# Transformer decoder layer with attention, context mixing and routed experts

A Trainium2 kernel in raw Bass, and a series of changes to it. Each change is traced through the code, then its result is given.

The kernel runs one decoder layer over 16 batches of 128 positions, with a separate instruction program for each engine inside one block. A slot loop from `FIRST_SLOT` to `LAST_SLOT` interleaves the projections by `group`, the scores and weighted values, the per-batch `chain` steps, the gate logits and the routing, and products share the PSUM buffers `pM`, `pX`, `pS`, `pT` and `pO`. The feed-forward part then works through 16 shared tiles and 39 routed tiles, and the routed results go through `ys` in DRAM and come back as the two halves of `Y`. The vector engine adds these halves and the shared result into `S`, which reuses `PT`, the normalisation statistics follow, and the normalised rows go to `Z`, which reuses `X`, and then to `out`. All order between engines, and most order between dependent instructions of one engine, comes from counting semaphores.

## The inputs

The reference program's inputs, by name, type and shape:

~~~text
x: float32 [16, 128, 128]
ctx_1024: float32 [16, 120, 128]
L0_attn_wq_c: float32 [128]
L0_attn_wq_b: float32 [128]
L0_attn_wk_c: float32 [128]
L0_attn_wk_b: float32 [128]
L0_attn_wv_c: float32 [128]
L0_attn_wv_b: float32 [128]
L0_attn_wo_c: float32 [128]
L0_attn_wo_b: float32 [128]
L0_xattn_w_sim: float32 [384]
L0_xattn_b_sim: float32 [1]
L0_xattn_W_qv: float32 [512, 128]
L0_xattn_b_qv: float32 [128]
L0_ffn_gate_w: float32 [8, 128]
L0_ffn_gate_b: float32 [8]
L0_ffn_w1: float32 [8, 128, 512]
L0_ffn_b1: float32 [8, 512]
L0_ffn_w3: float32 [8, 128, 512]
L0_ffn_b3: float32 [8, 512]
L0_ffn_w2: float32 [8, 256, 128]
L0_ffn_b2: float32 [8, 128]
L0_ffn_sw1: float32 [128, 512]
L0_ffn_sb1: float32 [512]
L0_ffn_sw3: float32 [128, 512]
L0_ffn_sb3: float32 [512]
L0_ffn_sw2: float32 [256, 128]
L0_ffn_sb2: float32 [128]
~~~

## The kernel

This version passes the check below. Parts that the changes do not touch are left out, as marked.

~~~python
from contextlib import ExitStack
import numpy as np
import concourse.bass as bass
from concourse import mybir
F32 = mybir.dt.float32
F32R = mybir.dt.float32r
BF16 = mybir.dt.bfloat16
I32 = mybir.dt.int32
ALU = mybir.AluOpType
ACT = mybir.ActivationFunctionType
AX = mybir.AxisListType
P = 128
B = 16
D = 128
NC = 120
H, HD = 16, 8
E = 8
I2, I = 512, 256
G4 = 4
NG = B // G4
U = 4
HG = H // U
RQ = 3 * HD
RM = RQ + 2
SCALE = float(HD) ** -0.5
EPS = 1e-5
ALPHA, LIMIT = 1.702, 7.0
BIG = 1e30
NA = 16
NR = (2 * B * P + E * (P - 1)) // P
NT = NR + B
BROWS = ((E + 1) * I2 // P, (E + 1) * I2 // P, (E + 1) * D // P)
LEAD = 6
GROUP_STEPS = {-4: 0, -3: 1, 0: 2}
FIRST_SLOT, LAST_SLOT = -G4 * U - 4, 72
EARLY = (7,)
MIDDLE = (5, 6)
PREP_SLOT = -11
LOOP = NA + 4
ROUTE = 7
PAIRS = (NR - 5) // 2
QUADS = (NR - 7) // 4
XW = D + 2
CAP = B * P + P
DUMMY = E * CAP
TOKENS = B * P
SMALL = 10
COUNT_STEP, ROUTE_STEPS = 7, 10
ROUTE_SLOT = 25
SCATTER_SLOT = ROUTE_SLOT + ROUTE_STEPS
FFN_SLOT = 67
def decoder_layer(nc, x, ctx_1024, wq_c, wq_b, wk_c, wk_b, wv_c, wv_b, wo_c, wo_b, w_sim, b_sim, W_qv, b_qv,
                  gate_w, gate_b, w1, b1, w3, b3, w2, b2, sw1, sb1, sw3, sb3, sw2, sb2, out):
    circ_scr = nc.dram_tensor("circ_scr", (4, P, 2 * D), F32)
    bias_scr = nc.dram_tensor("bias_scr", (3, sum(BROWS), P), BF16)
    parts_scr = nc.dram_tensor("parts_scr", (NG, 2, H, 3, HD, G4 * P), F32)
    xs = nc.dram_tensor("xs", (DUMMY + P, XW), F32)
    ys = nc.dram_tensor("ys", (2 * TOKENS + P, D), F32)
    ctx = ExitStack()
    with ctx:
        def sb(name, shape, dt=F32):
            return ctx.enter_context(nc.sbuf_tensor(name, shape, dt))
        def ps(name, shape):
            return ctx.enter_context(nc.psum_tensor(name, shape, F32))
        def sem(name):
            return ctx.enter_context(nc.semaphore(name))
        ident = sb("ident", [P, P])
        before = sb("before", [P, P])
        ones = sb("ones", [P, P])
        bias_rows = sb("bias_rows", [9, 3, P], BF16)
        head_ones = sb("head_ones", [P, U, 32])
        neg_half = sb("neg_half", [P, 1])
        iota8 = sb("iota8", [P, E])
        iota_t = sb("iota_t", [1, NR])
        iota_rows = sb("iota_rows", [1, NR])
        region = sb("region", [P, E])
        zero = sb("zero", [P, 1])
        dest = sb("dest", [P, 2, B])
        pad_row = sb("pad_row", [P, XW])
        circ = sb("circ", [P, 4, D])
        qk_bias = sb("qk_bias", [P, 2])
        bv_row = sb("bv_row", [P, D])
        bo_row = sb("bo_row", [P, D])
        bqv_row = sb("bqv_row", [P, D])
        gateb_row = sb("gateb_row", [P, E])
        ctx_sb = sb("ctx_sb", [NC, B, D])
# ... lines 87 to 100 left out
        X = sb("X", [P, B, D])
        X2 = sb("X2", [P, B, XW])
        X2T = sb("X2T", [P, 2, P])
        XT = sb("XT", [P, 2, G4 * P])
# ... lines 105 to 111 left out
        PT = sb("PT", [P, 4, HG * P])
# ... lines 113 to 118 left out
        XB = sb("XB", [P, 2, D])
        R = sb("R", [P, 2, D])
# ... lines 121 to 136 left out
        A = sb("A", [P, 2, NC])
        AT = sb("AT", [NC, 2, P])
# ... lines 139 to 173 left out
        XR = sb("XR", [P, 2, XW])
        row_dest = sb("row_dest", [P, 4], I32)
        row_weight = sb("row_weight", [P, 4])
        XH = sb("XH", [P, 2, 3 * P])
# ... lines 178 to 182 left out
        YO = sb("YO", [P, 2, D])
        Z = X
        Y = [t[:].bitcast(F32).rearrange("p k j (c n) -> p (k j c) n", n=D) for t in (Qst, Kst)]
        S = PT
# ... lines 187 to 242 left out
        gwT_ps, gwT_sb = sem("gwT_ps"), sem("gwT_sb")
        cT_ps, cT_sb, sr_sb, row_ps, row_sb = (sem(n) for n in ("cT_ps", "cT_sb", "sr_sb", "row_ps", "row_sb"))
        bias_step = sem("bias_step")
        w2_half = sem("w2_half")
        lg_ps, lg_sb, rt, rlog_sb, rexp_sb, picked, cnt_ps, cnt_sb, slots_sb, tab_sb, pad_sb, marked = (
            sem(n) for n in ("lg_ps", "lg_sb", "rt", "rlog_sb", "rexp_sb", "picked", "cnt_ps", "cnt_sb", "slots_sb", "tab_sb", "pad_sb", "marked"))
        t_ps, xh_sb, a_ps, b_ps, up1_sb, prod_sb = (sem(n) for n in ("t_ps", "xh_sb", "a_ps", "b_ps", "up1_sb", "prod_sb"))
        g_sb, l_sb, th_sb, gt_sb, h_sb, y_ps, y_sb = (sem(n) for n in ("g_sb", "l_sb", "th_sb", "gt_sb", "h_sb", "y_ps", "y_sb"))
        meta_sb = sem("meta_sb")
        f1_sb, f2_sb, f3_sb, fs_sb, fm_sb, fv_sb, fr_sb, fo_sb, fo2_sb = (
            sem(n) for n in ("f1_sb", "f2_sb", "f3_sb", "fs_sb", "fm_sb", "fv_sb", "fr_sb", "fo_sb", "fo2_sb"))
        block = ctx.enter_context(nc.Block())
        def chain_steps(n):
            t, j = n // U, n % U
            found = [(t - 2, 4 + j)] + ([(t - 3, 8)] if j == 0 else [])
            if j:
                found.append((t - 1, j))
            return [(b, k) for b, k in found if 0 <= b < B]
        def group_step(n):
            for g in range(NG):
                if n - G4 * U * (g - 1) in GROUP_STEPS:
                    return g, GROUP_STEPS[n - G4 * U * (g - 1)]
            return None
        def logit_bank(b):
            return pM[:, 0:E] if b < B - 2 else pX[:, b % 2, 0:E]
        def count_bank(g):
            return pM[:, 0:2 * G4 * E] if g < NG - 1 else pX[:, 1, 0:2 * G4 * E]
        def shared_batch(pos):
            return pos if pos < NA else pos - NR
        def qcols(b):
            return slice((b % G4) * P, (b % G4 + 1) * P)
        @block.sync
        def _(sp):
# ... lines 276 to 407 left out
            for par in range(2):
                sp.wait_ge(s_ysc[par], 16 * ((NR - 1 - par) // 2 + 1))
            for g in range(NG):
                for k in range(2):
                    sp.dma_start(Y[k][:, g * G4:(g + 1) * G4, :],
                                 ys.ap()[k * TOKENS + g * G4 * P:k * TOKENS + (g + 1) * G4 * P, :].rearrange(
                                     "(b s) d -> s b d", s=P)).then_inc(s_y[g], 16)
            for g in range(NG):
                sp.wait_ge(fo_sb, g + 1)
                if g == NG - 1:
                    sp.wait_ge(fo2_sb, 1)
                sp.dma_start(out[g * G4:(g + 1) * G4].rearrange("b s d -> s b d"), Z[:, g * G4:(g + 1) * G4, :]).then_inc(s_out, 16)
            sp.wait_ge(s_out, 16 * NG)
        @block.gpsimd
        def _(pool):
            pool.memset(ident[:], 0.0).then_inc(c_ident, 1)
            pool.memset(ones[:], 1.0)
            pool.memset(pad_row[:], 0.0).then_inc(c_zero, 1)
            pool.wait_ge(c_ident, 1)
            pool.affine_select(out=ident[:], in_=ident[:], compare_op=ALU.not_equal, fill=1.0, base=0,
                               pattern=[[-1, P]], channel_multiplier=1).then_inc(c_ident, 1)
            pool.memset(Kst[:].bitcast(F32), 1.0)
            pool.memset(Qst[:].bitcast(F32), 0.0).then_inc(c_pool, 1)
# ... lines 431 to 437 left out
            pool.affine_select(out=bias_rows[:], in_=bias_rows[:], compare_op=ALU.is_ge, fill=0.0, base=0,
                               pattern=[[-3, 3], [0, P]], channel_multiplier=1).then_inc(c_bias, 1)
            pool.wait_ge(c_bias, 3)
            pool.affine_select(out=bias_rows[:], in_=bias_rows[:], compare_op=ALU.is_ge, fill=0.0, base=2,
                               pattern=[[3, 3], [0, P]], channel_multiplier=-1).then_inc(c_bias, 1)
            pool.wait_ge(c_pool, 3)
            for j in range(U):
                pool.memset(head_ones[:, j, HD * j:HD * (j + 1)], 1.0)
            pool.wait_ge(c_zero, 1)
            pool.affine_select(out=before[:], in_=ones[:], compare_op=ALU.is_gt, fill=0.0, base=0,
                               pattern=[[1, P]], channel_multiplier=-1)
            pool.iota(iota8[:], [[1, E]], base=-E, channel_multiplier=0, allow_small_or_imprecise_dtypes=True)
            pool.iota(iota_t[:], [[1, NR]], base=0, channel_multiplier=0, allow_small_or_imprecise_dtypes=True)
            pool.iota(iota_rows[:], [[P, NR]], base=0, channel_multiplier=0, allow_small_or_imprecise_dtypes=True)
            pool.iota(region[:], [[CAP, E]], base=0, channel_multiplier=0, allow_small_or_imprecise_dtypes=True)
            pool.iota(dest[:], [[TOKENS, 2], [P, B]], base=0, channel_multiplier=1, allow_small_or_imprecise_dtypes=True)
            pool.iota(pad_row[:, D:D + 1], [[0, 1]], base=2 * TOKENS, channel_multiplier=1, allow_small_or_imprecise_dtypes=True)
            pool.memset(expert_of[:], E).then_inc(c_pool, 1)
            def root(ag, ve, rs, mv, out_ve, out_rs, b):
                p = b % 2
                pool.wait_ge(ag, b + 1)
                pool.tensor_scalar(out_ve[:, p:p + 1], mv[:, p, 1:2], EPS, None, ALU.add).then_inc(ve, 1)
                pool.wait_ge(ve, b + 1)
                pool.tensor_tensor(out_rs[:, p:p + 1], out_ve[:, p:p + 1], neg_half[:], ALU.pow).then_inc(rs, 1)
            def mark(g, k):
# ... lines 463 to 478 left out
            for n in range(FIRST_SLOT, LAST_SLOT + 1):
                for b, k in chain_steps(n):
# ... lines 481 to 486 left out
                    elif k == 5:
                        pool.wait_ge(hq_sb, b + 1)
                        pool.tensor_tensor(hq_x[:, p, :], X1T[:, p, :], hqT[:, p, :], ALU.mult).then_inc(hqx_sb, 1)
                    elif k == 7:
                        root(mv2_sb, ve2_sb, rs2_sb, meanvar2, vareps2, rstd2, b)
# ... lines 492 to 503 left out
                if n >= 14 and n % 4 == 2 and (n - 14) // 4 <= E:
                    e = (n - 14) // 4
                    pool.wait_ge(s_w[e], 48)
                    pool.tensor_scalar(W2[:, e * I:(e + 1) * I], W2[:, e * I:(e + 1) * I], 0.5, None, ALU.mult).then_inc(w2_half, 1)
                if n == 10:
                    pool.wait_ge(s_biasf, 96)
# ... lines 510 to 519 left out
            def add_shared(g):
                pos = G4 * (g + 1) - 1
                pool.wait_ge(y_sb, (pos if pos < NA else NR + pos) + 1)
                pool.tensor_tensor(Z[:, g * G4:(g + 1) * G4, :], Z[:, g * G4:(g + 1) * G4, :], X2[:, g * G4:(g + 1) * G4, 0:D],
                                   ALU.add).then_inc(f1_sb, 1)
            for g in range((NA - 2) // G4):
                add_shared(g)
# ... lines 527 to 554 left out
            for g in range(NG):
                here = slice(g * G4, (g + 1) * G4)
                mean, var = (meanvar3[:, here, i:i + 1].rearrange("p b o -> p (b o)") for i in range(2))
                pool.wait_ge(fm_sb, G4 * (g + 1))
                pool.tensor_scalar(vareps3[:, here], var, EPS, None, ALU.add).then_inc(fv_sb, 1)
                pool.tensor_scalar(shift3[:, here], mean, -1.0, None, ALU.mult).then_inc(fv_sb, 1)
                pool.wait_ge(fv_sb, 2 * g + 1)
                pool.tensor_tensor(rstd3[:, here], vareps3[:, here], neg_half[:].to_broadcast([P, G4]), ALU.pow).then_inc(fr_sb, 1)
                pool.wait_ge(fr_sb, 2 * g + 1)
                pool.wait_ge(fv_sb, 2 * g + 2)
                pool.tensor_tensor(shift3[:, here], shift3[:, here], rstd3[:, here], ALU.mult).then_inc(fr_sb, 1)
        @block.scalar
        def _(act):
            def context(q):
                act.wait_ge(cT_ps, q + 1)
                act.wait_ge(sr_sb, q + 1)
                act.copy(ctxT[:], pX[:, 1, 0:4 * NC]).then_inc(cT_sb, 1)
                act.wait_ge(row_ps, q + 1)
                act.activation(sim_row[32 * q:32 * q + 1, :], pX[32 * q:32 * q + 1, 0, 0:4 * NC], ACT.Identity,
                               bias=bsim[32 * q:32 * q + 1, :], scale=1.0).then_inc(row_sb, 1)
            def group(g, k):
                if k == 0:
                    act.wait_ge(xT_ps, g + 1)
                    if g >= 2:
                        act.wait_ge(v_ps, G4 * (g - 1))
                    act.copy(XT[:, g % 2, :], pM[:]).then_inc(xT_sb, 1)
                else:
                    i = k - 1
                    if g == 0 and k == 1:
                        act.wait_ge(s_qkb, 32)
                    act.wait_ge(qk_ps, 2 * g + i + 1)
                    if g:
                        act.wait_ge(s_parts[i][g - 1], 48)
                    act.activation(qk_hi[:, i, :], pM[:], ACT.Identity, bias=qk_bias[:, i:i + 1],
                                   scale=1.0).then_inc(hi_sb, 1)
            def exps(u):
                act.wait_ge(sT_ps, u + 1)
                if u >= 4:
                    act.wait_ge(pv_ps, u - 3)
                act.activation(PT[:, u % 4, :], pT[:, u % 2, :], ACT.Exp, scale=SCALE).then_inc(p_sb, 1)
            def chain(b, k):
                p = b % 2
                if k == 2:
                    act.wait_ge(x1T_ps, b + 1)
                    act.copy(X1T[:, p, :], pX[:, p, 0:P]).then_inc(x1T_sb, 1)
                elif k == 3:
                    act.wait_ge(nm_sb, b + 1)
                    act.activation(Aexp[:, p, :], pX[:, p, 0:NC], ACT.Exp, bias=neg_rowmax[:, p:p + 1], scale=1.0,
                                   accum_out=Asum[:, p:p + 1]).then_inc(ae_sb, 1)
                elif k == 4:
                    act.wait_ge(top_sb, b + 1)
                    act.activation(batt[:, p, :], pX[0:1, p, P:2 * P], ACT.Exp, bias=top[:, p:p + 1], scale=-1.0,
                                   accum_out=batt_sum[:, p:p + 1]).then_inc(be_sb, 1)
                    act.copy(AT[:, p, :], pX[0:NC, p, 0:P]).then_inc(aT_sb, 1)
                elif k == 5:
                    act.wait_ge(hq_ps, b + 1)
                    act.copy(batt_col[:, p:p + 1], pX[:, p, P:P + 1])
                    act.copy(hqT[:, p, :], pX[:, p, 0:P]).then_inc(hq_sb, 1)
                elif k == 6:
                    act.wait_ge(hc_ps, b + 1)
                    act.copy(hc[:, p:p + 1], pX[:, p, 0:1]).then_inc(hc_sb, 1)
                elif k == 8:
                    act.wait_ge(x2T_ps, b + 1)
                    act.copy(X2T[:, p, :], pX[:, p, 0:P]).then_inc(x2T_sb, 1)
            def copy_logits(b):
                act.wait_ge(lg_ps, b + 1)
                act.copy(logit[:, b, :], logit_bank(b)).then_inc(lg_sb, 1)
            def front(n):
                early = [c for c in chain_steps(n) if c[1] in EARLY]
                late = [c for c in chain_steps(n) if c[1] not in EARLY]
                if n >= -2 and n % U == 2 and (n + 2) // U < B:
                    b = (n + 2) // U
                    act.wait_ge(mxT_ps, b + 1)
                    if b >= 2:
                        act.wait_ge(s_maxrow[b % 2], 2 * 16 * (b // 2))
                    act.copy(maxT[:, b % 2, :], pM[0:2 * H, 0:P]).then_inc(mxT_sb, 1)
                for b, k in early:
                    chain(b, k)
                if 0 <= n < U * B:
                    exps(n)
                for b, k in late:
                    chain(b, k)
                if n % U == 1 and 0 <= (n - 13) // U < B:
                    copy_logits((n - 13) // U)
                if group_step(n):
                    group(*group_step(n))
            def tile(m, p, ring, stored, first=False, tanh=True, up=True, y=True):
                act.wait_ge(t_ps, m + 2)
                if first:
                    act.copy(XH[:, p, 2 * P:3 * P], pO[:, 2 * P:3 * P]).then_inc(xh_sb, 1)
                else:
                    act.copy(XH[:, p, :], pO[:, 0:3 * P]).then_inc(xh_sb, 1)
                if tanh:
                    act.wait_ge(g_sb, m)
                    act.activation(th[:, 1 - p, :], gclip[:, 1 - p, :], ACT.Tanh, scale=ALPHA / 2).then_inc(th_sb, 1)
                if up:
                    act.wait_ge(a_ps, m + 1)
                    act.copy(up1[:, p, :], pS[:, p, :]).then_inc(up1_sb, 1)
                if y:
                    act.wait_ge(y_ps, m - 1)
                    if ring is None:
                        act.copy(Z[:, shared_batch(m - 2), :], pM[:, 0:D]).then_inc(y_sb, 1)
                    else:
                        act.wait_ge(meta_sb, m - 1 - NA)
                        if stored is not None:
                            act.wait_ge(s_ysc[p], 16 * stored)
                        act.mul(YO[:, p, :], pM[:, 0:D], row_weight[:, ring:ring + 1]).then_inc(y_sb, 1)
            def tile_static(m):
                i = m - 2 - NA
                routed = 0 <= i < NR
                tile(m, m % 2, i % 4 if routed else None, i // 2 if routed and i >= 2 else None, first=m < 2, tanh=1 <= m <= NT,
                     up=0 <= m < NT, y=m >= 2)
            def route_exp(g):
                act.wait_ge(rlog_sb, g + 1)
                act.activation(rexp[:], logit[:, g * G4:(g + 1) * G4, :], ACT.Exp).then_inc(rexp_sb, 1)
            act.wait_ge(c_ident, 2)
            act.copy(ident_r[:], ident[:]).then_inc(c_identr, 1)
            for n in range(FIRST_SLOT, LAST_SLOT + 1):
                if n == PREP_SLOT:
                    act.wait_ge(gwT_ps, 1)
                    act.copy(gwT[:], pX[:, 0, 0:E]).then_inc(gwT_sb, 1)
                    for q in range(4):
                        context(q)
                front(n)
                for g in range(NG - 1):
                    if n == G4 * U * g + ROUTE_SLOT:
                        route_exp(g)
                if n >= FFN_SLOT - 1:
                    tile_static(n - FFN_SLOT)
            copy_logits(B - 1)
            for m in range(LAST_SLOT - FFN_SLOT + 1, LOOP):
                if m == ROUTE:
                    route_exp(NG - 1)
                tile_static(m)
            with act.Fori(0, QUADS) as q:
                for u in range(4):
                    tile(q * 4 + (LOOP + u), u % 2, (2 + u) % 4, q * 2 + (1 + u // 2))
            for m in range(LOOP + 4 * QUADS, NT + 2):
                tile_static(m)
            for g in range(NG):
                act.wait_ge(fr_sb, 2 * (g + 1))
                for b in range(g * G4, min((g + 1) * G4, B - 2)):
                    ins = act.activation(Z[:, b, :], S[:, g, (b % G4) * D:(b % G4 + 1) * D], ACT.Identity, bias=shift3[:, b:b + 1],
                                         scale=rstd3[:, b:b + 1])
                ins.then_inc(fo_sb, 1)
        @block.vector
        def _(dve):
            def context(q):
                dve.wait_ge(cT_ps, q + 1)
                dve.tensor_scalar(sim_rhs[:, 4 * q:4 * q + 4, :], pX[:, 1, 0:4 * NC].rearrange("p (b j) -> p b j", b=4),
                                  wsim[:, 2:3], wsim[:, 0:1], ALU.mult, ALU.add).then_inc(sr_sb, 1)
            def group(g, k):
                if k:
                    i = k - 1
                    dve.wait_ge(hi_sb, 2 * g + i + 1)
                    dve.scalar_tensor_tensor(out=qk_lo[:, i, :], in0=pM[:], scalar=qk_bias[:, i:i + 1],
                                             in1=qk_hi[:, i, :].bitcast(F32), op0=ALU.add, op1=ALU.subtract).then_inc(lo_sb, 1)
            def values(b):
                dve.wait_ge(v_ps, b + 1)
                if b == 0:
                    dve.wait_ge(c_v, 1)
                if b >= 2:
                    dve.wait_ge(pv_ps, U * (b - 1))
                to = bass.AP(Vz, (b % 2) * HG * U * 32, [[2 * HG * U * 32, P], [U * 32, HG], [32 + HD, U], [1, HD]])
                dve.tensor_tensor(to, pM[:, 0:D].rearrange("p (g j d) -> p g j d", g=HG, j=U),
                                  bv_row[:].rearrange("p (g j d) -> p g j d", g=HG, j=U), ALU.add).then_inc(v_sb, 1)
# ... lines 721 to 737 left out
            def attention_out(b):
                p = b % 2
                dve.wait_ge(inv_sb, b + 1)
                dve.tensor_tensor(attnT[:, p, :], pO[:, 0:P], inv_den[:, p, :], ALU.mult).then_inc(attn_sb, 1)
            def norm_stats(b, src, st, mv, s_src, s_st, s_mv):
                p = b % 2
# ... lines 744 to 747 left out
            def chain_a(b, k):
# ... lines 749 to 758 left out
                elif k == 4:
                    dve.wait_ge(aT_ps, b + 1)
                    dve.tensor_reduce(out=top[:, p:p + 1], in_=pX[0:1, p, P:2 * P], axis=AX.X, op=ALU.min).then_inc(top_sb, 1)
                elif k == 6:
                    dve.wait_ge(hc_sb, b + 1)
                    dve.scalar_tensor_tensor(out=wx[:, p, :], in0=wqv[:, 3, :], scalar=hc[:, p:p + 1], in1=wqv[:, 0, :],
                                             op0=ALU.mult, op1=ALU.add).then_inc(wx_sb, 1)
                elif k == 7:
                    dve.wait_ge(x2_ps, b + 1)
# ... lines 768 to 770 left out
            def chain_b(b, k):
                p = b % 2
                if k == 1:
                    dve.wait_ge(rs_sb, b + 1)
                    dve.tensor_scalar(X1[:, p, :], R[:, p, :], meanvar[:, p, 0:1], rstd[:, p:p + 1], ALU.subtract,
                                      ALU.mult).then_inc(x1_sb, 1)
                elif k == 3:
                    dve.wait_ge(ae_sb, b + 1)
                    dve.reciprocal(Ainv[:, p:p + 1], Asum[:, p:p + 1]).then_inc(ai_sb, 1)
                    dve.wait_ge(ai_sb, b + 1)
                    dve.tensor_scalar(A[:, p, :], Aexp[:, p, :], Ainv[:, p:p + 1], None, ALU.mult).then_inc(a_sb, 1)
                elif k == 7:
                    dve.wait_ge(rs2_sb, b + 1)
                    dve.tensor_scalar(X2[:, b, 0:D], R2[:, p, :], meanvar2[:, p, 0:1], rstd2[:, p:p + 1], ALU.subtract,
                                      ALU.mult).then_inc(x2_sb, 1)
            def front(n):
                steps = chain_steps(n)
# ... lines 788 to 809 left out
            def tile(i, p):
                dve.wait_ge(b_ps, i + 1)
                dve.wait_ge(up1_sb, i + 1)
                dve.tensor_tensor(prod[:, p, :], pT[:, p, :], up1[:, p, :], ALU.mult).then_inc(prod_sb, 1)
                dve.wait_ge(prod_sb, i + 1)
                dve.tensor_scalar(gclip[:, p, :], prod[:, p, 0:I2:2], LIMIT, None, ALU.min).then_inc(g_sb, 1)
                dve.tensor_scalar(lclip[:, p, :], prod[:, p, 1:I2:2], LIMIT, -LIMIT, ALU.min, ALU.max).then_inc(l_sb, 1)
                dve.wait_ge(th_sb, i + 1)
                dve.scalar_tensor_tensor(out=gate[:, p, :], in0=th[:, p, :], scalar=1.0, in1=gclip[:, p, :], op0=ALU.add,
                                         op1=ALU.mult).then_inc(gt_sb, 1)
                dve.wait_ge(l_sb, i + 1)
                dve.wait_ge(gt_sb, i + 1)
                dve.scalar_tensor_tensor(out=hid[:, p, :], in0=lclip[:, p, :], scalar=1.0, in1=gate[:, p, :], op0=ALU.add,
                                         op1=ALU.mult).then_inc(h_sb, 1)
# ... lines 824 to 834 left out
            def largest(g):
                dve.wait_ge(lg_sb, G4 * (g + 1))
                if g:
                    dve.wait_ge(rexp_sb, g)
                here = logit[:, g * G4:(g + 1) * G4, :]
                link(dve.tensor_reduce(out=rtop[:], in_=here, axis=AX.X, op=ALU.max))
                dve.tensor_tensor(here, here, over_e(rtop), ALU.subtract).then_inc(rlog_sb, 1)
            def choose_a(src):
                link(dve.tensor_reduce(out=rtop[:], in_=src[:], axis=AX.X, op=ALU.max))
# ... lines 844 to 859 left out
            def first_rows(g):
                bank = count_bank(g).rearrange("p (k b e) -> p k b e", k=2, b=G4)
                link(dve.tensor_copy(first_row[:, 0, :], region[:] if g == 0 else first_row[:, G4, :]))
                dve.wait_ge(cnt_ps, g + 1)
                for c in range(G4):
                    link(dve.tensor_tensor(first_row[:, c + 1, :], first_row[:, c, :], bank[:, 1, c, :], ALU.add))
                dve.tensor_tensor(cand[:], bank[:, 0], first_row[:, 0:G4, :], ALU.add).then_inc(cnt_sb, 1)
            def choice_rows(g):
                dve.wait_ge(cnt_sb, g + 1)
                link(dve.tensor_tensor(picked_of[:], pick[:], over_k(cand), ALU.mult))
                link(dve.tensor_reduce(out=slot_f[:], in_=picked_of[:], axis=AX.X, op=ALU.add))
                dve.tensor_copy(slot[:, :, g * G4:(g + 1) * G4], slot_f[:]).then_inc(slots_sb, 1)
# ... lines 872 to 883 left out
            def tile_table():
# ... lines 885 to 890 left out
                link(dve.tensor_tensor(row_f[:], row_f[:], iota_rows[:], ALU.add))
                dve.tensor_scalar(row_of[:], row_f[:], float(DUMMY), None, ALU.min).then_inc(tab_sb, 1)
            def routing(g, k):
                if k == 0:
# ... lines 895 to 905 left out
                elif k == 5:
                    choose_b(1)
                    dve.tensor_tensor(both[:], pick[:, 0], pick[:, 1], ALU.add).then_inc(picked, 1)
                elif k == 6:
                    weights(g)
                elif k == COUNT_STEP:
                    first_rows(g)
                elif k == COUNT_STEP + 1:
                    choice_rows(g)
            def sum_choices(g):
                here = slice(g * G4, (g + 1) * G4)
                dve.wait_ge(s_y[g], 32)
                dve.tensor_tensor(S[:, g, :].rearrange("p (b d) -> p b d", b=G4), Y[0][:, here, :], Y[1][:, here, :],
                                  ALU.add).then_inc(f2_sb, 1)
            def final_sums(g):
                here = slice(g * G4, (g + 1) * G4)
                sums = S[:, g, :].rearrange("p (b d) -> p b d", b=G4)
                dve.wait_ge(f2_sb, g + 1)
                dve.wait_ge(f1_sb, g + 1)
                dve.tensor_tensor(sums, sums, Z[:, here, :], ALU.add).then_inc(f3_sb, 1)
                dve.wait_ge(f3_sb, g + 1)
                for c in range(G4):
                    dve.bn_stats(stats3[:, g * G4 + c, :], sums[:, c, :]).then_inc(fs_sb, 1)
                if g + 1 < NG:
                    sum_choices(g + 1)
                for c in range(G4):
                    dve.wait_ge(fs_sb, g * G4 + c + 1)
                    dve.bn_aggr(meanvar3[:, g * G4 + c, :], stats3[:, g * G4 + c, :]).then_inc(fm_sb, 1)
            dve.memset(Kdiag[:].bitcast(F32), 0.0).then_inc(c_kdiag, 1)
            dve.memset(Vz[:], 0.0).then_inc(c_v, 1)
            for n in range(FIRST_SLOT, LAST_SLOT + 1):
                if n == PREP_SLOT:
                    dve.wait_ge(s_small, 16 * SMALL)
                    for q in range(4):
# ... lines 940 to 953 left out
                    expert_tiles()
                if m == ROUTE + 4:
                    tile_table()
                tile(m - 1, (m - 1) % 2)
            with dve.Fori(0, PAIRS) as q:
                for u in range(2):
                    tile(q * 2 + (LOOP - 1 + u), (LOOP - 1 + u) % 2)
            for m in range(LOOP + 2 * PAIRS, NT + 1):
                tile(m - 1, (m - 1) % 2)
            sum_choices(0)
            for g in range(NG):
                final_sums(g)
            dve.wait_ge(fr_sb, 2 * NG)
            for b in range(B - 2, B):
                ins = dve.tensor_scalar(Z[:, b, :], S[:, NG - 1, (b % G4) * D:(b % G4 + 1) * D], rstd3[:, b:b + 1], shift3[:, b:b + 1],
                                        ALU.mult, ALU.add)
            ins.then_inc(fo2_sb, 1)
        @block.tensor
        def _(pe):
            issued = {"qk": 0, "v": 0, "x": 0, "m": 0, "l": 0, "c": 0}
            def projections_free():
                for s, k in ((xT_sb, "x"), (lo_sb, "qk"), (v_sb, "v"), (mxT_sb, "m"), (lg_sb, "l"), (cnt_sb, "c")):
                    if issued[k]:
                        pe.wait_ge(s, issued[k])
            def group(g, k):
                projections_free()
                if k == 0:
                    pe.wait_ge(s_x[g], 16)
                    pe.wait_ge(c_ident, 2)
                    for c in range(G4):
                        mm = pe.transpose(pM[:, c * P:(c + 1) * P], X[:, g * G4 + c, :], ident[:])
                    mm.then_inc(xT_ps, 1)
                    issued["x"] += 1
                else:
                    pe.wait_ge(s_circ, 64)
                    pe.wait_ge(xT_sb, g + 1)
                    pe.matmul(pM[:], circ[:, k - 1, :], XT[:, g % 2, :], start=True, stop=True).then_inc(qk_ps, 1)
                    issued["qk"] += 1
            def values(b):
                projections_free()
                pe.matmul(pM[:, 0:D], XT[:, (b // G4) % 2, qcols(b)], circ[:, 2, :], start=True, stop=True).then_inc(v_ps, 1)
                issued["v"] += 1
            def scores(u):
                b, j = u // U, u % U
                pe.wait_ge(s_qst[(b // 2) % 2], HG * 16 * (b // 4 + 1))
                pe.wait_ge(s_kdiag[b % 2], HG * 16 * (b // 2 + 1))
                if u >= 2:
                    pe.wait_ge(max_sb, u - 1)
                pe.matmul(pS[:, u % 2, :], Qst[:, (b // 2) % 2, j, (b % 2) * P:(b % 2 + 1) * P],
                          Kdiag[:, b % 2, j, :, :], start=True, stop=True).then_inc(s_ps, 1)
            def scores_less_max(u):
                b, j = u // U, u % U
                pe.wait_ge(s_kst[(b // 2) % 2], HG * 16 * (b // 4 + 1))
                pe.wait_ge(s_qdiag[b % 2], HG * 16 * (b // 2 + 1))
                pe.wait_ge(s_maxrow[b % 2], 2 * 16 * (b // 2 + 1))
                if u >= 2:
                    pe.wait_ge(p_sb, u - 1)
                pe.matmul(pT[:, u % 2, :], Kst[:, (b // 2) % 2, j, (b % 2) * P:(b % 2 + 1) * P],
                          Qdiag[:, b % 2, j, :, :], start=True, stop=True).then_inc(sT_ps, 1)
            def weighted_values(u):
# ... lines 1014 to 1027 left out
                mm.then_inc(pv_ps, 1)
            def max_transposes(b):
                projections_free()
                pe.wait_ge(mx_parts, b + 1)
                if b == 0:
                    pe.wait_ge(c_identr, 1)
                pe.matmul(pM[0:2 * H, 0:P], max_parts[:].rearrange("p k h -> p (k h)"), ident_r[:], start=True,
                          stop=True).then_inc(mxT_ps, 1)
                issued["m"] += 1
            def logits(b):
                pe.wait_ge(x2T_sb, b + 1)
                if b < B - 2:
                    projections_free()
                    issued["l"] += 1
                pe.matmul(logit_bank(b), X2T[:, b % 2, :], gwT[:], start=True, stop=True).then_inc(lg_ps, 1)
            def counts(g):
                pe.wait_ge(picked, g + 1)
                if g < NG - 1:
                    projections_free()
                    issued["c"] += 1
                else:
                    pe.wait_ge(lg_sb, B)
                picks = both[:].rearrange("p b e -> p (b e)")
                pe.matmul(count_bank(g)[:, 0:G4 * E], before[:], picks, start=True, stop=True)
                pe.matmul(count_bank(g)[:, G4 * E:2 * G4 * E], ones[:], picks, start=True, stop=True).then_inc(cnt_ps, 1)
            def chain(b, k):
                p = b % 2
                if k == 1:
                    pe.wait_ge(attn_sb, b + 1)
                    if b >= 2:
                        pe.wait_ge(x2T_sb, b - 1)
                    else:
                        pe.wait_ge(row_sb, 4)
                        pe.wait_ge(cT_sb, 4)
                    pe.matmul(pX[:, p, 0:D], attnT[:, p, :], circ[:, 3, :], start=True, stop=True).then_inc(o_ps, 1)
                elif k == 2:
                    pe.wait_ge(x1_sb, b + 1)
                    pe.transpose(pX[:, p, 0:P], X1[:, p, :], ident[:]).then_inc(x1T_ps, 1)
                elif k == 3:
                    pe.wait_ge(x1T_sb, b + 1)
                    pe.wait_ge(sr_sb, 4)
                    pe.matmul(pX[:, p, 0:NC], X1T[:, p, :], sim_rhs[:, b, :], start=True, stop=False)
                    q = 32 * (b // 4)
                    pe.matmul(pX[:, p, 0:NC], ones[q:q + 1, :], sim_row[q:q + 1, (b % 4) * NC:(b % 4 + 1) * NC], start=False,
                              stop=True).then_inc(sim_ps, 1)
                elif k == 4:
                    pe.wait_ge(a_sb, b + 1)
                    pe.transpose(pX[0:NC, p, 0:P], A[:, p, :], ident[:])
                    pe.matmul(pX[0:1, p, P:2 * P], neg_rowmax[:, p:p + 1], ident[:], start=True, stop=True).then_inc(aT_ps, 1)
                elif k == 5:
                    pe.wait_ge(aT_sb, b + 1)
                    pe.wait_ge(s_ctx, 16)
                    pe.matmul(pX[:, p, 0:P], ctx_sb[:, b, :], AT[:, p, :], start=True, stop=True)
                    pe.wait_ge(bi_sb, b + 1)
                    pe.matmul(pX[:, p, P:P + 1], batt[:, p, :], batt_inv[:, p:p + 1], start=True, stop=True).then_inc(hq_ps, 1)
                elif k == 6:
                    pe.wait_ge(hq_sb, b + 1)
                    pe.matmul(pX[:, p, 0:1], X1[:, p, :], batt_col[:, p:p + 1], start=True, stop=True).then_inc(hc_ps, 1)
                elif k == 7:
                    pe.wait_ge(wx_sb, b + 1)
                    pe.wait_ge(hqx_sb, b + 1)
                    pe.matmul(pX[:, p, 0:D], X1T[:, p, :], wx[:, p, :], start=True, stop=False)
                    pe.matmul(pX[:, p, 0:D], hqT[:, p, :], wqv[:, 1, :], start=False, stop=False)
                    pe.matmul(pX[:, p, 0:D], hq_x[:, p, :], wqv[:, 2, :], start=False, stop=True).then_inc(x2_ps, 1)
                elif k == 8:
                    pe.wait_ge(x2_sb, b + 1)
                    pe.transpose(pX[:, p, 0:P], X2[:, b, 0:D], ident[:]).then_inc(x2T_ps, 1)
            def front(n):
                steps = chain_steps(n)
                if 0 <= n + LEAD < U * B:
                    scores(n + LEAD)
                if n >= -2 and n % U == 2 and (n + 2) // U < B:
                    max_transposes((n + 2) // U)
                for b, k in steps:
                    if k in EARLY:
                        chain(b, k)
                if 0 <= n < U * B:
                    scores_less_max(n)
                for b, k in steps:
                    if k in MIDDLE:
                        chain(b, k)
                if 0 <= n - 1 < U * B:
                    weighted_values(n - 1)
                for b, k in steps:
                    if k not in EARLY + MIDDLE:
                        chain(b, k)
                if n % U == 1 and 0 <= (n - 13) // U < B:
                    logits((n - 13) // U)
                if group_step(n):
                    group(*group_step(n))
                if n % U == U - 1 and 0 <= (n + 1) // U < B:
                    values((n + 1) // U)
                for g in range(NG - 1):
                    if n == G4 * U * g + ROUTE_SLOT + COUNT_STEP:
                        counts(g)
            def tile(m, p, rows, loaded, e_up, e_y, hidden=True, up=True, y=True):
                if loaded is not None:
                    pe.wait_ge(s_load[1 - p], 16 * loaded)
                if hidden:
                    pe.wait_ge(h_sb, m - 1)
                pe.wait_ge(xh_sb, m + 1) if not (isinstance(m, int) and m < 0) else None
                if hidden:
                    for k in range(2):
                        mm = pe.transpose(pO[:, k * P:(k + 1) * P], hid[:, p, k * P:(k + 1) * P], ident[:])
                if rows is not None:
                    mm = pe.transpose(pO[:, 2 * P:3 * P], rows, ident[:])
                mm.then_inc(t_ps, 1)
                def product(bank, W, k, done, free):
                    if not (isinstance(m, int) and m < 2):
                        pe.wait_ge(free, m - 1)
                    pe.matmul(bank, XH[:, 1 - p, 2 * P:3 * P], W[:, bass.ds(e_up * I2, I2)], start=True, stop=False)
                    pe.matmul(bank, bias_rows[:, k, :], bias3[:, bass.ds(e_up * I2, I2)], start=False,
                              stop=True).then_inc(done, 1)
                if up:
                    product(pS[:, p, :], W1, 0, a_ps, up1_sb)
                if y:
                    pe.wait_ge(xh_sb, m + 2)
                    if not (isinstance(m, int) and m < 3):
                        pe.wait_ge(y_sb, m - 2)
                    for k in range(2):
                        pe.matmul(pM[:, 0:D], XH[:, p, k * P:(k + 1) * P], W2[:, bass.ds(e_y * I + k * D, D)],
                                  start=(k == 0), stop=False)
                    pe.matmul(pM[:, 0:D], bias_rows[:, 2, :], bias3[:, bass.ds(e_y * D, D)], start=False,
                              stop=True).then_inc(y_ps, 1)
                if up:
                    product(pT[:, p, :], W3, 1, b_ps, prod_sb)
            def expert(i):
                return pe.value_load(expert_of[0:1, bass.ds(i, 1)], min_val=0, max_val=E)
            def tile_static(m, e_up=E, e_y=E):
                rows, loaded = None, None
                if NA <= m + 1 < NA + NR:
                    rows, loaded = XR[:, (m + 1) % 2, 0:D], (m + 1 - NA) // 2 + 1
                elif m + 1 < NT:
                    rows = X2[:, shared_batch(m + 1), 0:D]
                tile(m, m % 2, rows, loaded, e_up, e_y, hidden=m >= 2, up=0 <= m < NT, y=m >= 2)
# ... lines 1163 to 1185 left out
                    for e in range(E + 1):
                        pe.wait_ge(s_w[e], 48)
                    pe.wait_ge(w2_half, E + 1)
                    pe.wait_ge(s_bias3, 48)
                    pe.wait_ge(c_bias, 4)
                if n >= FFN_SLOT - 1:
                    tile_static(n - FFN_SLOT)
            logits(B - 1)
            for m in range(LAST_SLOT - FFN_SLOT + 1, LOOP):
                if m == ROUTE + 2:
                    counts(NG - 1)
                if m == NA:
                    pe.wait_ge(tab_sb, 1)
                tile_static(m, e_up=E if m < NA else expert(m), e_y=E if m - 2 < NA else expert(m - 2))
            with pe.Fori(0, PAIRS) as q:
                for u in range(2):
                    m = q * 2 + (LOOP + u)
                    tile(m, u, XR[:, 1 - u, 0:D], q + (5 + u) // 2 + 1, expert(m), expert(m - 2))
            for m in range(LOOP + 2 * PAIRS, NT + 2):
                tile_static(m, e_up=E if m >= NA + NR or m >= NT else expert(m), e_y=E if m - 2 >= NA + NR else expert(m - 2))
_INS = ["x", "ctx_1024", "L0_attn_wq_c", "L0_attn_wq_b", "L0_attn_wk_c", "L0_attn_wk_b", "L0_attn_wv_c", "L0_attn_wv_b",
# ... lines 1207 to 1209 left out
def kernel(**inputs):
# ... lines 1211 to 1214 left out
    for name in _INS:
        a = np.ascontiguousarray(inputs[name])
        arrays[f"in_{name}"] = a
        args.append(nc.dram_tensor(f"in_{name}", a.shape, mybir.dt.from_np(a.dtype), kind="ExternalInput").ap())
    args.append(nc.dram_tensor("out_0", (B, P, D), F32, kind="ExternalOutput").ap())
# ... lines 1220 to 1223 left out
~~~

## The check

Each version is built for the chip and then run in the instruction-level simulator with its race detector on. The run must end, and the outputs must be finite and agree with the reference within bounds. A version can fail by a data race (a PSUM bank conflict among them), a semaphore race, a deadlock, NaN or inf, wrong values, a read of memory that it has not written, or a refusal by the build. The simulator fills memory that was never written with NaN and refuses most reads of bytes that still belong to an earlier tile.

## Change 1, to the kernel above

~~~diff
--- before.py
+++ after.py
@@ -33,8 +33,8 @@
 LEAD = 6
 GROUP_STEPS = {-4: 0, -3: 1, 0: 2}
 FIRST_SLOT, LAST_SLOT = -G4 * U - 4, 72
+MIDDLE = (5, 6)
 EARLY = (7,)
-MIDDLE = (5, 6)
 PREP_SLOT = -11
 LOOP = NA + 4
 ROUTE = 7
@@ -74,6 +74,7 @@
         iota_t = sb("iota_t", [1, NR])
         iota_rows = sb("iota_rows", [1, NR])
         region = sb("region", [P, E])
+        iota_p = sb("iota_p", [P, 1])
         zero = sb("zero", [P, 1])
         dest = sb("dest", [P, 2, B])
         pad_row = sb("pad_row", [P, XW])
@@ -249,8 +250,8 @@
         t_ps, xh_sb, a_ps, b_ps, up1_sb, prod_sb = (sem(n) for n in ("t_ps", "xh_sb", "a_ps", "b_ps", "up1_sb", "prod_sb"))
         g_sb, l_sb, th_sb, gt_sb, h_sb, y_ps, y_sb = (sem(n) for n in ("g_sb", "l_sb", "th_sb", "gt_sb", "h_sb", "y_ps", "y_sb"))
         meta_sb = sem("meta_sb")
-        f1_sb, f2_sb, f3_sb, fs_sb, fm_sb, fv_sb, fr_sb, fo_sb, fo2_sb = (
-            sem(n) for n in ("f1_sb", "f2_sb", "f3_sb", "fs_sb", "fm_sb", "fv_sb", "fr_sb", "fo_sb", "fo2_sb"))
+        f1_sb, f2_sb, f3_sb, fs_sb, fm_sb, fv_sb, fr_sb, fo_sb = (
+            sem(n) for n in ("f1_sb", "f2_sb", "f3_sb", "fs_sb", "fm_sb", "fv_sb", "fr_sb", "fo_sb"))
         block = ctx.enter_context(nc.Block())
         def chain_steps(n):
             t, j = n // U, n % U
@@ -414,8 +415,6 @@
                                      "(b s) d -> s b d", s=P)).then_inc(s_y[g], 16)
             for g in range(NG):
                 sp.wait_ge(fo_sb, g + 1)
-                if g == NG - 1:
-                    sp.wait_ge(fo2_sb, 1)
                 sp.dma_start(out[g * G4:(g + 1) * G4].rearrange("b s d -> s b d"), Z[:, g * G4:(g + 1) * G4, :]).then_inc(s_out, 16)
             sp.wait_ge(s_out, 16 * NG)
         @block.gpsimd
@@ -450,6 +449,7 @@
             pool.iota(iota_t[:], [[1, NR]], base=0, channel_multiplier=0, allow_small_or_imprecise_dtypes=True)
             pool.iota(iota_rows[:], [[P, NR]], base=0, channel_multiplier=0, allow_small_or_imprecise_dtypes=True)
             pool.iota(region[:], [[CAP, E]], base=0, channel_multiplier=0, allow_small_or_imprecise_dtypes=True)
+            pool.iota(iota_p[:], [[0, 1]], base=0, channel_multiplier=1, allow_small_or_imprecise_dtypes=True)
             pool.iota(dest[:], [[TOKENS, 2], [P, B]], base=0, channel_multiplier=1, allow_small_or_imprecise_dtypes=True)
             pool.iota(pad_row[:, D:D + 1], [[0, 1]], base=2 * TOKENS, channel_multiplier=1, allow_small_or_imprecise_dtypes=True)
             pool.memset(expert_of[:], E).then_inc(c_pool, 1)
@@ -693,8 +693,9 @@
                 tile_static(m)
             for g in range(NG):
                 act.wait_ge(fr_sb, 2 * (g + 1))
-                for b in range(g * G4, min((g + 1) * G4, B - 2)):
-                    ins = act.activation(Z[:, b, :], S[:, g, (b % G4) * D:(b % G4 + 1) * D], ACT.Identity, bias=shift3[:, b:b + 1],
+                for c in range(G4):
+                    b = g * G4 + c
+                    ins = act.activation(Z[:, b, :], S[:, g, c * D:(c + 1) * D], ACT.Identity, bias=shift3[:, b:b + 1],
                                          scale=rstd3[:, b:b + 1])
                 ins.then_inc(fo_sb, 1)
         @block.vector
@@ -912,22 +913,17 @@
                     first_rows(g)
                 elif k == COUNT_STEP + 1:
                     choice_rows(g)
-            def sum_choices(g):
-                here = slice(g * G4, (g + 1) * G4)
-                dve.wait_ge(s_y[g], 32)
-                dve.tensor_tensor(S[:, g, :].rearrange("p (b d) -> p b d", b=G4), Y[0][:, here, :], Y[1][:, here, :],
-                                  ALU.add).then_inc(f2_sb, 1)
             def final_sums(g):
                 here = slice(g * G4, (g + 1) * G4)
                 sums = S[:, g, :].rearrange("p (b d) -> p b d", b=G4)
+                dve.wait_ge(s_y[g], 32)
+                dve.tensor_tensor(sums, Y[0][:, here, :], Y[1][:, here, :], ALU.add).then_inc(f2_sb, 1)
                 dve.wait_ge(f2_sb, g + 1)
                 dve.wait_ge(f1_sb, g + 1)
                 dve.tensor_tensor(sums, sums, Z[:, here, :], ALU.add).then_inc(f3_sb, 1)
                 dve.wait_ge(f3_sb, g + 1)
                 for c in range(G4):
                     dve.bn_stats(stats3[:, g * G4 + c, :], sums[:, c, :]).then_inc(fs_sb, 1)
-                if g + 1 < NG:
-                    sum_choices(g + 1)
                 for c in range(G4):
                     dve.wait_ge(fs_sb, g * G4 + c + 1)
                     dve.bn_aggr(meanvar3[:, g * G4 + c, :], stats3[:, g * G4 + c, :]).then_inc(fm_sb, 1)
@@ -960,14 +956,8 @@
                     tile(q * 2 + (LOOP - 1 + u), (LOOP - 1 + u) % 2)
             for m in range(LOOP + 2 * PAIRS, NT + 1):
                 tile(m - 1, (m - 1) % 2)
-            sum_choices(0)
             for g in range(NG):
                 final_sums(g)
-            dve.wait_ge(fr_sb, 2 * NG)
-            for b in range(B - 2, B):
-                ins = dve.tensor_scalar(Z[:, b, :], S[:, NG - 1, (b % G4) * D:(b % G4 + 1) * D], rstd3[:, b:b + 1], shift3[:, b:b + 1],
-                                        ALU.mult, ALU.add)
-            ins.then_inc(fo2_sb, 1)
         @block.tensor
         def _(pe):
             issued = {"qk": 0, "v": 0, "x": 0, "m": 0, "l": 0, "c": 0}
~~~

The change moves the writing of the last two batches' normalised rows to the scalar engine, drops `fo2_sb`, folds `sum_choices` into `final_sums`, and adds an unread `iota_p`. Two things are to be checked: whether `fo_sb` alone covers every write of `Z` that the output DMAs read, and whether `f2_sb` reaches `g + 1` only once the sum in `S` for group `g` is complete.

The scalar engine's last loop now runs `c` over `G4` = 4 batches of each group, so one engine writes the normalised rows of all 16 batches of `Z`. `ins.then_inc(fo_sb, 1)` sits on the fourth activation. The Trainium skill's PSUM page calls ScalarE's queue strict FIFO and has an engine-attached increment fire on completion, so `fo_sb` at `g + 1` stands for all four writes of group `g`. The vector writes of batches 14 and 15 go together with the wait on `fo2_sb`.

Each `final_sums(g)` waits for `s_y[g]` at 32, two DMAs of 16, and issues one sum that adds 1 to `f2_sb`. The calls run for g = 0 to 3, so increment `g + 1` belongs to group `g`, and `dve.wait_ge(f2_sb, g + 1)` stands before the first read of that sum. `f3_sb`, `fs_sb` and `fm_sb` then lead to the two `fr_sb` increments per group. The activations wait for `2 * (g + 1)` of them, after `S` is final and the old `Z` has been read.

Verdict: it passes the check.

Result: the version passed the check.

## Change 2, on top of change 1

~~~diff
--- before.py
+++ after.py
@@ -1066,9 +1066,9 @@
                     pe.matmul(pX[0:1, p, P:2 * P], neg_rowmax[:, p:p + 1], ident[:], start=True, stop=True).then_inc(aT_ps, 1)
                 elif k == 5:
                     pe.wait_ge(aT_sb, b + 1)
+                    pe.wait_ge(bi_sb, b + 1)
                     pe.wait_ge(s_ctx, 16)
                     pe.matmul(pX[:, p, 0:P], ctx_sb[:, b, :], AT[:, p, :], start=True, stop=True)
-                    pe.wait_ge(bi_sb, b + 1)
                     pe.matmul(pX[:, p, P:P + 1], batt[:, p, :], batt_inv[:, p:p + 1], start=True, stop=True).then_inc(hq_ps, 1)
                 elif k == 6:
                     pe.wait_ge(hq_sb, b + 1)
@@ -1086,29 +1086,26 @@
                 steps = chain_steps(n)
                 if 0 <= n + LEAD < U * B:
                     scores(n + LEAD)
-                if n >= -2 and n % U == 2 and (n + 2) // U < B:
-                    max_transposes((n + 2) // U)
                 for b, k in steps:
-                    if k in EARLY:
+                    if k >= 4:
                         chain(b, k)
                 if 0 <= n < U * B:
                     scores_less_max(n)
                 for b, k in steps:
-                    if k in MIDDLE:
+                    if k < 4:
                         chain(b, k)
                 if 0 <= n - 1 < U * B:
                     weighted_values(n - 1)
-                for b, k in steps:
-                    if k not in EARLY + MIDDLE:
-                        chain(b, k)
-                if n % U == 1 and 0 <= (n - 13) // U < B:
-                    logits((n - 13) // U)
+                if n >= -2 and n % U == 2 and (n + 2) // U < B:
+                    max_transposes((n + 2) // U)
                 if group_step(n):
                     group(*group_step(n))
                 if n % U == U - 1 and 0 <= (n + 1) // U < B:
                     values((n + 1) // U)
+                if n % U == 1 and 0 <= (n - 13) // U < B:
+                    logits((n - 13) // U)
                 for g in range(NG - 1):
-                    if n == G4 * U * g + ROUTE_SLOT + COUNT_STEP:
+                    if n == G4 * U * g + ROUTE_SLOT + ROUTE_STEPS:
                         counts(g)
             def tile(m, p, rows, loaded, e_up, e_y, hidden=True, up=True, y=True):
                 if loaded is not None:
@@ -1182,7 +1179,7 @@
                     tile_static(n - FFN_SLOT)
             logits(B - 1)
             for m in range(LAST_SLOT - FFN_SLOT + 1, LOOP):
-                if m == ROUTE + 2:
+                if m == ROUTE + ROUTE_STEPS:
                     counts(NG - 1)
                 if m == NA:
                     pe.wait_ge(tab_sb, 1)
~~~

The change reorders the tensor engine's work within `front`, moves the `bi_sb` wait ahead of a matmul, and issues `counts` later. Two things are to be checked: whether the order of `group` and `logits` on `pM` agrees with the scalar engine's order of `group` and `copy_logits`, and whether `counts(NG - 1)` precedes every tensor-engine wait that depends on its `cnt_ps`, `tab_sb` included.

Slot n = 13 holds both steps: (13 - 13) // 4 = 0 selects batch 0 for the logits, and 13 - 16 = -3 selects step 1 of group 2. The scalar engine's `front` runs `copy_logits(0)` first, which waits for `lg_ps` at 1, and then `group(2, 1)`. The tensor engine now issues `group(2, 1)` first, which fills `pM` and sets `issued["qk"]` to 5, and then `logits(0)`, which calls `projections_free()`.

That call waits for `lo_sb` at 5. The vector engine's `group(2, 1)` adds the fifth, after `hi_sb` reaches 5. The scalar engine's `group(2, 1)` adds the fifth `hi_sb`, but it stands behind `copy_logits(0)`. That copy needs `lg_ps` at 1, which `logits(0)` raises only past its wait for `lo_sb`. With `lo_sb` and `hi_sb` at 4 and `lg_ps` at 0, no engine moves.

The second place is reversed too: `counts(NG - 1)` falls at m = 17, behind `pe.wait_ge(tab_sb, 1)` at m = 16. That loop follows the slot loop, so slot 13 is met first.

Verdict: it deadlocks.

Result: the version deadlocked.

~~~text
DeadlockException: Deadlock detected!
simulate(): machine quiescent with 14 timeline(s) still parked — deadlock:
  Core 0: DVE waits for ACT, ACT waits for PE, PE waits for DVE.
  The program has branches, so an instruction said to be still to come may never run.
  Core 0: DVE is stuck at I-2387 (TensorScalarPtr, kernel.py:711): hi_sb (Sem161) is 4 and must be >= 5. ACT I-1482 (Activation, kernel.py:588) would add 1, but comes 2 instructions after I-1479, where ACT is stuck; 3 more instructions would add to it.
  Core 0: ACT is stuck at I-1479 (TensorCopy, kernel.py:621): lg_ps (Sem221) i
~~~

## Change 3, to the kernel above

~~~diff
--- before.py
+++ after.py
@@ -693,8 +693,9 @@
                 tile_static(m)
             for g in range(NG):
                 act.wait_ge(fr_sb, 2 * (g + 1))
-                for b in range(g * G4, min((g + 1) * G4, B - 2)):
-                    ins = act.activation(Z[:, b, :], S[:, g, (b % G4) * D:(b % G4 + 1) * D], ACT.Identity, bias=shift3[:, b:b + 1],
+                for c in range(G4):
+                    b = g * G4 + c
+                    ins = act.activation(Z[:, b, :], S[:, g, c * D:(c + 1) * D], ACT.Identity, bias=shift3[:, b:b + 1],
                                          scale=rstd3[:, b:b + 1])
                 ins.then_inc(fo_sb, 1)
         @block.vector
~~~

The change makes the scalar engine's final loop write all four batches of each group of `Z`, while the vector engine's closing loop over the last two batches stays. Two things are to be checked: whether all writes of `Z[:, B - 2:B]` by the two engines are ordered, and whether `fo_sb` and `fo2_sb` together cover every write that the last output DMA reads.

For g = 3 the scalar loop now covers b = 12 to 15, so it writes `Z[:, 14, :]` and `Z[:, 15, :]`. The vector engine's loop `for b in range(B - 2, B):` writes the same two batches. The scalar side starts after `act.wait_ge(fr_sb, 2 * (g + 1))`, which is 8, and the vector side after `dve.wait_ge(fr_sb, 2 * NG)`, also 8. The same last increment of `fr_sb` releases both. Neither loop waits for `fo_sb` or `fo2_sb`, so no line places the scalar write of batch 14 before or after the vector write of it. This is a race between two writes of `Z`, which is `X`.

The output side holds. The last DMA waits for `fo_sb` at 4, raised by the scalar engine's activation of batch 15, and for `fo2_sb` at 1, raised by the vector engine's write of batch 15.

Both engines compute `S` times `rstd3` plus `shift3` from the same finished operands. On a chip either order would leave the normalised rows up to rounding, so the ordering rule is what is broken.

Verdict: it fails with a data race.

Result: the version failed with a data race.

~~~text
RaceCondition: Single-core race (core 0)
WRITE(X) without proper synchronization with prior op WRITE(X) which is DVE instruction #835, but this WRITE is only synchronized with DVE instructions through #834.
Prior Instruction I-3664 : DVE TensorScalarPtr wait:S[fr_sb]>=8 out=[dt.float32@X_set+1792:[[2048, 128], [1, 128]]] in=[dt.float32@PT_set+1792:[[2048, 128], [1, 128]], dt.float32@rstd3_set+14:[[16, 128], [1, 1]], dt.float32@shift3_set+14:[[16, 128], [1, 1]]] op0=AluOpType.mult reverse0=False op1=AluOpType.add reverse1=False apply_transpose=False is_tensor_scalar_addr=False is_scalar_tensor_tensor=False is_tensor_tensor_scan=False negate_second_output=False 
[cut]
~~~
